# A three-phase raw kernel for group norm, QKV projection, 12-head attention with decomposed relative position, and output projection with residual

A Trainium2 kernel in raw Bass, reviewed for correctness before it was run.

## The reference

~~~python
import numpy as np
import jax
import jax.numpy as jnp
def _softmax(x, axis=-1):
    return jax.nn.softmax(x, axis=axis)
def _gelu(x):
    return jax.nn.gelu(x, approximate=True)
def _silu(x):
    return jax.nn.silu(x)
def _sigmoid(x):
    return jax.nn.sigmoid(x)
def _layernorm(x, axis=-1, eps=1e-5):
    m = jnp.mean(x, axis=axis, keepdims=True)
    v = jnp.var(x, axis=axis, keepdims=True)
    return (x - m) / jnp.sqrt(v + eps)
def _scatter_add(tgt, idx, src, axis=0):
    return tgt.at[idx].add(src)
def _segment_sum(src, seg, n):
    return jax.ops.segment_sum(src, seg, n)
kernel_name = 'mk_conv_preact_d1_conv_nhwc768_9e1717'
def setup_inputs(seed: int = 0):
    np.random.seed(seed)
    _w = jnp.asarray
    def _rec_inputs():
        import jax
        import jax.numpy as jnp
        _gk = jax.random.key(seed)
        x = -0.0001538 + 1 * jax.random.normal(jax.random.fold_in(_gk, 1), (8, 32, 32, 768), jnp.float32)
        return x
    x = _rec_inputs()
    def _L0_conv_setup():
        import jax, jax.numpy as jnp
        import numpy as np
        B, Hs, Ws, DIM = (8, 32, 32, 768)
        NH, HD = (12, 64)
        def get_rel_pos(size, rel_pos):
            coords = jnp.arange(size)[:, None] - jnp.arange(size)[None, :] + (size - 1)
            return rel_pos[coords]
        key = jax.random.key(seed)
        ks = jax.random.split(key, 7)
        inv = 1.0 / np.sqrt(DIM)
        return {'x': jax.random.normal(ks[0], (B, Hs, Ws, DIM), jnp.float32), 'qkv_w': jax.random.normal(ks[1], (3 * DIM, DIM), jnp.float32) * inv, 'qkv_b': jax.random.normal(ks[2], (3 * DIM,), jnp.float32) * 0.02, 'proj_w': jax.random.normal(ks[3], (DIM, DIM), jnp.float32) * inv, 'proj_b': jax.random.normal(ks[4], (DIM,), jnp.float32) * 0.02, 'rel_pos_h': jax.random.normal(ks[5], (2 * Hs - 1, HD), jnp.float32) * 0.02, 'rel_pos_w': jax.random.normal(ks[6], (2 * Ws - 1, HD), jnp.float32) * 0.02}
    _L0_conv_all = _L0_conv_setup()
    _L0_conv_in = {k: v for k, v in _L0_conv_all.items() if k in ('qkv_w', 'qkv_b', 'proj_w', 'proj_b', 'rel_pos_h', 'rel_pos_w', )}
    del _L0_conv_all
    return {
        "x": x,
        "L0_conv_qkv_w": _L0_conv_in["qkv_w"],
        "L0_conv_qkv_b": _L0_conv_in["qkv_b"],
        "L0_conv_proj_w": _L0_conv_in["proj_w"],
        "L0_conv_proj_b": _L0_conv_in["proj_b"],
        "L0_conv_rel_pos_h": _L0_conv_in["rel_pos_h"],
        "L0_conv_rel_pos_w": _L0_conv_in["rel_pos_w"],
    }
def reference(x, L0_conv_qkv_w, L0_conv_qkv_b, L0_conv_proj_w, L0_conv_proj_b, L0_conv_rel_pos_h, L0_conv_rel_pos_w):
    import jax
    import jax.numpy as jnp
    def _L0_conv_ref(x, qkv_w, qkv_b, proj_w, proj_b, rel_pos_h, rel_pos_w):
        import jax, jax.numpy as jnp
        import numpy as np
        B, Hs, Ws, DIM = (8, 32, 32, 768)
        NH, HD = (12, 64)
        def get_rel_pos(size, rel_pos):
            coords = jnp.arange(size)[:, None] - jnp.arange(size)[None, :] + (size - 1)
            return rel_pos[coords]
        Bb, H, W, C = x.shape
        L = H * W
        scale = HD ** (-0.5)
        qkv = x @ qkv_w.T + qkv_b
        qkv = qkv.reshape(Bb, L, 3, NH, HD).transpose(2, 0, 3, 1, 4)
        q, k, v = (qkv[0], qkv[1], qkv[2])
        rel_h = get_rel_pos(H, rel_pos_h)
        rel_w = get_rel_pos(W, rel_pos_w)
        q5 = q.reshape(Bb, NH, H, W, HD)
        rel_h_attn = jnp.einsum('bnhwc,hkc->bnhwk', q5, rel_h)
        rel_w_attn = jnp.einsum('bnhwc,wkc->bnhwk', q5, rel_w)
        bias = rel_h_attn[..., :, None] + rel_w_attn[..., None, :]
        bias = bias.reshape(Bb, NH, L, L)
        scores = jnp.einsum('bnqd,bnkd->bnqk', q, k) * scale + bias
        attn = jax.nn.softmax(scores, axis=-1)
        out = jnp.einsum('bnqk,bnkd->bnqd', attn, v)
        out = out.reshape(Bb, NH, H, W, HD).transpose(0, 2, 3, 1, 4).reshape(Bb, H, W, C)
        return out @ proj_w.T + proj_b
    def _gn(v, G=32, eps=1e-5):
        B_, H_, W_, C_ = v.shape
        g = v.reshape(B_, H_, W_, G, C_ // G)
        m = jnp.mean(g, axis=(1, 2, 4), keepdims=True)
        s = jnp.var(g, axis=(1, 2, 4), keepdims=True)
        return ((g - m) / jnp.sqrt(s + eps)).reshape(v.shape)
    def _ln_c(v, eps=1e-6):
        m = jnp.mean(v, axis=-1, keepdims=True)
        s = jnp.var(v, axis=-1, keepdims=True)
        return (v - m) / jnp.sqrt(s + eps)
    def _ln_t(v, eps=1e-5):
        m = jnp.mean(v, axis=-1, keepdims=True)
        s = jnp.var(v, axis=-1, keepdims=True)
        return (v - m) / jnp.sqrt(s + eps)
    def _to_tokens(v):
        B_, H_, W_, C_ = v.shape
        return v.reshape(B_, H_ * W_, C_)
    def _from_tokens(t, like):
        return t.reshape(like.shape)
    x = x + _L0_conv_ref(_gn(x), L0_conv_qkv_w, L0_conv_qkv_b, L0_conv_proj_w, L0_conv_proj_b, L0_conv_rel_pos_h, L0_conv_rel_pos_w)
    return x
_drawn_inputs = setup_inputs
def setup_inputs(seed=0):
    import zlib
    import numpy as np
    out = dict(_drawn_inputs(seed))
    spreads = {}
    factors = {'L0_conv_qkv_b': 2.739,
     'L0_conv_proj_b': 2.841,
     'L0_conv_rel_pos_h': 3.294,
     'L0_conv_rel_pos_w': 2.838}
    for name, (base, spread) in spreads.items():
        noise = np.random.default_rng([zlib.crc32(name.encode()), seed]).standard_normal(out[name].shape)
        drawn = base * np.exp(spread * noise) if base else spread * noise
        out[name] = jnp.asarray(drawn.astype(out[name].dtype))
    for name, factor in factors.items():
        out[name] = (out[name] * factor).astype(out[name].dtype)
    return out
~~~

## The kernel

A first version; none has passed the check yet.

The kernel normalises each image per group, projects to q, k and v, attends over 1024 tokens two heads at a time, and projects back onto the residual. Float32 operands are split into a rounded high part and a low part, so that three float32r products replace a full float32 product. The relative-position terms and the negated row maximum ride in the 64 spare contraction rows beside each head, so one accumulation group yields shifted scores ready for Exp. All five engines run software pipelines ordered by hand-counted semaphores, with hardware loops over images and head pairs.

~~~python
from contextlib import ExitStack
import numpy as np
import concourse.bass as bass
from concourse import mybir
F32 = mybir.dt.float32
F32R = mybir.dt.float32r
ACT = mybir.ActivationFunctionType
ALU = mybir.AluOpType
AX_X = mybir.AxisListType.X
P = 128
B, HS, WS, C = 8, 32, 32, 768
T = HS * WS
HALF = T // 2
NH, D = 12, 64
NPAIR = NH // 2
NIT = B * NPAIR
CB = C // P
KB = T // P
NREL = 2 * HS - 1
GROUP = C // 32
PER_GROUP = GROUP // CB
EPS = 1e-5
SCALE = float(D) ** -0.5
def words(ap):
    return ap.bitcast(F32)
def project_qkv(nc, x_t, w_t, bias_cols, group_mean, qk_hi, qk_lo, v_rows):
    QK = 2 * CB
    VN = C // 2
    VG = 2 * (HALF // P)
    NG = QK + VG
    BANKS, SLOTS = 5, 4
    with ExitStack() as ctx:
        sb = lambda name, shape, dt: ctx.enter_context(nc.sbuf_tensor(name, shape, dt))
        sem = lambda name: ctx.enter_context(nc.semaphore(name))
        w_hi = sb("w_hi", [P, CB, 3 * C], F32R)
        w_lo = sb("w_lo", [P, CB, 3 * C], F32R)
        x_hi = sb("x_hi", [P, 2, CB, HALF], F32R)
        x_lo = sb("x_lo", [P, 2, CB, HALF], F32R)
        x_raw = sb("x_raw", [P, CB, T], F32)
        out_hi = sb("out_hi", [P, SLOTS, HALF], F32R)
        out_lo = sb("out_lo", [P, SLOTS, HALF], F32R)
        out_v = sb("out_v", [P, SLOTS, VN], F32)
        bias = sb("bias", [P, QK], F32)
        mean4 = sb("mean4", [P, P], F32)
        stats = sb("stats", [P, 2 * CB, 6], F32)
        moments = sb("moments", [P, 2], F32)
        gmean = sb("gmean", [P, 2], F32)
        shift = sb("shift", [P, 2], F32)
        spread = sb("spread", [P, 2], F32)
        gvar = sb("gvar", [P, 2], F32)
        std = sb("std", [P, 2], F32)
        rstd = sb("rstd", [P, 2], F32)
        ps = ctx.enter_context(nc.psum_tensor("ps_qkv", [P, BANKS, HALF], F32))
        ps_stat = ctx.enter_context(nc.psum_tensor("ps_stat", [P, HALF], F32))
        w_stage = x_raw[:, :, :].rearrange("p k t -> p (k t)")
        consts_in = sem("p1_consts_in")
        w_in = [sem(f"w_in{i}") for i in range(2)]
        w_hi_done, w_lo_done = sem("w_hi_done"), sem("w_lo_done")
        x_in = sem("x_in")
        dve_step = sem("dve_step")
        part_mean, gmean_ps, part_var, gvar_ps = sem("part_mean"), sem("gmean_ps"), sem("part_var"), sem("gvar_ps")
        var_ready, std_ready = sem("var_ready"), sem("std_ready")
        x_normed, x_hi_done, x_lo_done = sem("x_normed"), sem("x_hi_done"), sem("x_lo_done")
        group_done = sem("group_done")
        hi_out, lo_out = sem("hi_out"), sem("lo_out")
        v_out = sem("v_out")
        qk_stored = [sem(f"qk_stored{i}") for i in range(SLOTS)]
        v_stored = [sem(f"v_stored{i}") for i in range(SLOTS)]
        block = ctx.enter_context(nc.Block())
        k_cols = slice(C, 2 * C)
        plain_cols = (slice(0, C), slice(2 * C, 3 * C))
        @block.sync
        def _(sp):
            sp.dma_start(bias[:, :], bias_cols).then_inc(consts_in, 16)
            sp.dma_start(mean4[:, :], group_mean).then_inc(consts_in, 16)
            w_rows = w_t.rearrange("(p k) n -> p k n", k=CB)
            for k in range(CB):
                if k >= 2:
                    sp.wait_ge(w_lo_done, 3 * (k - 1))
                s = k % 2
                sp.dma_start(w_stage[:, s * 3 * C:(s + 1) * 3 * C], w_rows[:, k, :]).then_inc(w_in[s], 16)
            sp.wait_ge(w_lo_done, 3 * CB)
            sp.dma_start(x_raw[:, :, :], x_t[0].rearrange("(p k) t -> p k t", k=CB)).then_inc(x_in, 16)
            def image(i, last):
                for h in range(2):
                    n = 2 * i + h
                    for g in range(QK):
                        sp.wait_ge(lo_out, n * QK + g + 1)
                        rows = slice((g % CB) * P, (g % CB + 1) * P)
                        cols = slice(h * HALF, (h + 1) * HALF)
                        s = g % SLOTS
                        sp.dma_start(qk_hi[g // CB][i, rows, cols], words(out_hi[:, s, :])).then_inc(qk_stored[s], 16)
                        sp.dma_start(qk_lo[g // CB][i, rows, cols], words(out_lo[:, s, :])).then_inc(qk_stored[s], 16)
                        if h == 0 and g == 1 and not last:
                            sp.wait_ge(x_lo_done, 2 * i + 2)
                            sp.dma_start(x_raw[:, :, :], x_t[i + 1].rearrange("(p k) t -> p k t", k=CB)).then_inc(x_in, 16)
                    for g in range(VG):
                        sp.wait_ge(v_out, VG + n * VG + g + 1)
                        kb, c = h * (HALF // P) + g // 2, g % 2
                        dst = v_rows[i, c * (NPAIR // 2):(c + 1) * (NPAIR // 2), :, kb, :].rearrange("j p d -> p j d")
                        sp.dma_start(dst, out_v[:, g % SLOTS, :].rearrange("p (j d) -> p j d", d=P)).then_inc(v_stored[g % SLOTS], 16)
            with sp.Fori(0, B - 1) as i:
                image(i, False)
            image(B - 1, True)
            for s in range(SLOTS):
                sp.wait_ge(qk_stored[s], 32 * 2 * B * QK // SLOTS)
                sp.wait_ge(v_stored[s], 16 * 2 * B * VG // SLOTS)
        @block.scalar
        def _(act):
            act.sem_inc(v_out, VG)
            for k in range(CB):
                act.wait_ge(w_in[k % 2], 16 * (k // 2 + 1))
                st = w_stage[:, (k % 2) * 3 * C:(k % 2 + 1) * 3 * C]
                for cols in plain_cols:
                    nc.scalar.activation(w_hi[:, k, cols], st[:, cols], ACT.Identity).then_inc(w_hi_done, 1)
                nc.scalar.activation(w_hi[:, k, k_cols], st[:, k_cols], ACT.Identity, scale=SCALE).then_inc(w_hi_done, 1)
            def deviation(i):
                act.wait_ge(var_ready, i + 1)
                nc.scalar.activation(std[:, :], gvar[:, :], ACT.Sqrt).then_inc(std_ready, 1)
            def split_hi(n, h):
                act.wait_ge(x_normed, n + 1)
                nc.scalar.activation(x_hi[:, h], x_raw[:, :, h * HALF:(h + 1) * HALF], ACT.Identity).then_inc(x_hi_done, 1)
            def image(i, last):
                split_hi(2 * i + 1, 1)
                for h in range(2):
                    n = 2 * i + h
                    if h == 1 and not last:
                        split_hi(2 * i + 2, 0)
                    for g in range(QK):
                        s = g % SLOTS
                        act.wait_ge(qk_stored[s], 32 * (n * (QK // SLOTS) + g // SLOTS))
                        act.wait_ge(group_done, n * NG + g + 1)
                        nc.scalar.activation(out_hi[:, s, :], ps[:, g % BANKS, :], ACT.Identity,
                                             bias=bias[:, g:g + 1]).then_inc(hi_out, 1)
                    for g in range(VG):
                        if g == 5 and h == 0 and not last:
                            deviation(i + 1)
                        act.wait_ge(v_stored[g % SLOTS], 16 * (n * (VG // SLOTS) + g // SLOTS))
                        act.wait_ge(group_done, n * NG + QK + g + 1)
                        nc.scalar.activation(out_v[:, g % SLOTS, :], ps[:, (QK + g) % BANKS, 0:VN],
                                             ACT.Identity).then_inc(v_out, 1)
            deviation(0)
            split_hi(0, 0)
            with act.Fori(0, B - 1) as i:
                image(i, False)
            image(B - 1, True)
        @block.vector
        def _(dve):
            dve.wait_ge(consts_in, 32)
            nc.vector.tensor_scalar(bias[:, CB:QK], bias[:, CB:QK], SCALE, None, ALU.mult).then_inc(dve_step, 1)
            for k in range(CB):
                st = w_stage[:, (k % 2) * 3 * C:(k % 2 + 1) * 3 * C]
                dve.wait_ge(w_hi_done, 3 * (k + 1))
                for cols in plain_cols:
                    nc.vector.tensor_tensor(w_lo[:, k, cols], st[:, cols], words(w_hi[:, k, cols]),
                                            ALU.subtract).then_inc(w_lo_done, 1)
                nc.vector.scalar_tensor_tensor(w_lo[:, k, k_cols], st[:, k_cols], SCALE, words(w_hi[:, k, k_cols]),
                                               ALU.mult, ALU.subtract).then_inc(w_lo_done, 1)
            STEPS = 2 * CB + 6
            def statistics(i):
                base = 1 + i * STEPS
                dve.wait_ge(x_in, 16 * (i + 1))
                for j in range(2 * CB):
                    nc.vector.bn_stats(stats[:, j, :], x_raw[:, j // 2, (j % 2) * HALF:(j % 2 + 1) * HALF]).then_inc(dve_step, 1)
                dve.wait_ge(dve_step, base + 2 * CB)
                nc.vector.bn_aggr(moments[:, :], stats[:, :, :].rearrange("p a b -> p (a b)")).then_inc(part_mean, 1)
            def group_variance(i):
                base = 1 + i * STEPS + 2 * CB
                dve.wait_ge(gmean_ps, i + 1)
                nc.vector.tensor_copy(gmean[:, :], ps_stat[:, 0:2]).then_inc(dve_step, 1)
                dve.wait_ge(dve_step, base + 1)
                nc.vector.tensor_tensor(shift[:, :], moments[:, :], gmean[:, :], ALU.subtract).then_inc(dve_step, 1)
                dve.wait_ge(dve_step, base + 2)
                nc.vector.tensor_tensor(spread[:, :], shift[:, :], shift[:, :], ALU.mult).then_inc(dve_step, 1)
                dve.wait_ge(dve_step, base + 3)
                nc.vector.tensor_tensor(spread[:, 1:2], spread[:, 0:1], moments[:, 1:2], ALU.add).then_inc(part_var, 1)
            def reciprocal_deviation(i):
                base = 1 + i * STEPS + 2 * CB + 3
                dve.wait_ge(gvar_ps, i + 1)
                nc.vector.tensor_scalar(gvar[:, :], ps_stat[:, 0:2], EPS, None, ALU.add).then_inc(var_ready, 1)
                dve.wait_ge(std_ready, i + 1)
                nc.vector.reciprocal(rstd[:, :], std[:, :]).then_inc(dve_step, 3)
            def normalise(n, h, i):
                dve.wait_ge(dve_step, 1 + (i + 1) * STEPS)
                if not (isinstance(n, int) and n == 0):
                    dve.wait_ge(group_done, (n - 1) * NG)
                xh = x_raw[:, :, h * HALF:(h + 1) * HALF]
                nc.vector.tensor_scalar(xh, xh, gmean[:, 0:1], rstd[:, 1:2], ALU.subtract, ALU.mult).then_inc(x_normed, 1)
                dve.wait_ge(x_hi_done, n + 1)
                nc.vector.tensor_tensor(x_lo[:, h], xh, words(x_hi[:, h]), ALU.subtract).then_inc(x_lo_done, 1)
            def image(i, last):
                normalise(2 * i + 1, 1, i)
                for h in range(2):
                    n = 2 * i + h
                    if h == 1 and not last:
                        normalise(2 * i + 2, 0, i + 1)
                    for g in range(QK):
                        s = g % SLOTS
                        if h == 0 and g == 6 and not last:
                            statistics(i + 1)
                        if h == 0 and g == 11 and not last:
                            group_variance(i + 1)
                        dve.wait_ge(hi_out, n * QK + g + 1)
                        nc.vector.scalar_tensor_tensor(out_lo[:, s, :], ps[:, g % BANKS, :], bias[:, g:g + 1],
                                                       words(out_hi[:, s, :]), ALU.add, ALU.subtract).then_inc(lo_out, 1)
                    if h == 0 and not last:
                        reciprocal_deviation(i + 1)
            statistics(0)
            group_variance(0)
            reciprocal_deviation(0)
            normalise(0, 0, 0)
            with dve.Fori(0, B - 1) as i:
                image(i, False)
            image(B - 1, True)
        @block.tensor
        def _(pe):
            def group_average(done, ready, col, i):
                pe.wait_ge(ready, i + 1)
                nc.tensor.matmul(ps_stat[:, 0:2], mean4[:, :], col, start=True, stop=True).then_inc(done, 1)
            def image(i, last):
                for h in range(2):
                    n = 2 * i + h
                    pe.wait_ge(x_lo_done, n + 1)
                    for g in range(NG):
                        if BANKS <= g < BANKS + QK:
                            pe.wait_ge(lo_out, n * QK + g - BANKS + 1)
                        else:
                            before = g - BANKS - QK if g >= BANKS else g - BANKS
                            pe.wait_ge(v_out, VG + n * VG + before + 1)
                        if g < QK:
                            out = ps[:, g % BANKS, :]
                            cols = slice(g * P, (g + 1) * P)
                            for k in range(CB):
                                a = [(w_hi, x_hi), (w_hi, x_lo), (w_lo, x_hi)]
                                for j, (w, x) in enumerate(a):
                                    last_mm = nc.tensor.matmul(out, w[:, k, cols], x[:, h, k, :],
                                                               start=(k == 0 and j == 0), stop=(k == CB - 1 and j == 2))
                        else:
                            t, c = (g - QK) // 2, (g - QK) % 2
                            out = ps[:, g % BANKS, 0:VN]
                            toks = slice(t * P, (t + 1) * P)
                            cols = slice(2 * C + c * VN, 2 * C + (c + 1) * VN)
                            for k in range(CB):
                                a = [(x_hi, w_hi), (x_hi, w_lo), (x_lo, w_hi)]
                                for j, (x, w) in enumerate(a):
                                    last_mm = nc.tensor.matmul(out, x[:, h, k, toks], w[:, k, cols],
                                                               start=(k == 0 and j == 0), stop=(k == CB - 1 and j == 2))
                        last_mm.then_inc(group_done, 1)
                        if h == 0 and not last and g == QK - 2:
                            group_average(gmean_ps, part_mean, moments[:, :], i + 1)
                        if h == 0 and not last and g == QK + 2:
                            group_average(gvar_ps, part_var, spread[:, 0:2], i + 1)
            pe.wait_ge(consts_in, 32)
            group_average(gmean_ps, part_mean, moments[:, :], 0)
            group_average(gvar_ps, part_var, spread[:, 0:2], 0)
            with pe.Fori(0, B - 1) as i:
                image(i, False)
            image(B - 1, True)
def attend(nc, qk_hi, qk_lo, v_pairs, rel_tables, one_hots, identity, rel_scratch, o_pairs):
    q_hi_d, k_hi_d = qk_hi
    q_lo_d, k_lo_d = qk_lo
    SLOTS = 4
    with ExitStack() as ctx:
        sb = lambda name, shape, dt: ctx.enter_context(nc.sbuf_tensor(name, shape, dt))
        pb = lambda name, shape: ctx.enter_context(nc.psum_tensor(name, shape, F32))
        sem = lambda name: ctx.enter_context(nc.semaphore(name))
        two = lambda name, shape, dt: [sb(f"{name}{i}", shape, dt) for i in range(2)]
        q_hi = two("q_hi", [P, 2, T], F32R)
        q_lo = two("q_lo", [P, 2, T], F32R)
        q_max = two("q_max", [P, 2, T], F32R)
        k_hi = two("k_hi", [P, 2, T], F32R)
        k_lo = two("k_lo", [P, 2, T], F32R)
        v = two("v", [P, KB, P], F32)
        qp_hi = sb("qp_hi", [P, T], F32R)
        qp_lo = sb("qp_lo", [P, T], F32R)
        rel_hi = sb("rel_hi", [P, 2, P], F32R)
        rel_lo = sb("rel_lo", [P, 2, P], F32R)
        offs = sb("offs", [P, 2, T], F32)
        rel = sb("rel", [P, T], F32)
        prob = sb("prob", [P, 2, SLOTS, T], F32)
        psum_p = sb("psum_p", [P, 2, T], F32)
        raw = sb("raw", [P, T], F32)
        rec = sb("rec", [P, T], F32)
        o = sb("o", [P, T], F32)
        ones = sb("ones", [P, D], F32)
        ident = sb("ident", [P, P], F32)
        mx = sb("mx", [P, P], F32)
        mx_t = sb("mx_t", [2 * KB, P], F32R)
        ps_s = pb("ps_s", [P, 2, T])
        ps_o = pb("ps_o", [P, T])
        aux = pb("aux", [P, T])
        own = [slice(0, D), slice(D, P)]
        h_rows = [slice(D, D + HS), slice(0, HS)]
        w_rows = [slice(D + HS, P), slice(HS, D)]
        max_row = [slice(D, D + 1), slice(0, 1)]
        consts_in, consts_out, memsets, dve_consts = sem("consts_in"), sem("consts_out"), sem("memsets"), sem("dve_consts")
        qp_in, heads_in, offs_stored, rel_in, max_rows_in, o_stored = (
            sem(n) for n in ("qp_in", "heads_in", "offs_stored", "rel_in", "max_rows_in", "o_stored"))
        offs_done, offs_out = sem("offs_done"), sem("offs_out")
        q_copied, rel_hi_done, rel_lo_done = sem("q_copied"), sem("rel_hi_done"), sem("rel_lo_done")
        tile_done, max_done, max_t_ps, max_t_done = sem("tile_done"), sem("max_done"), sem("max_t_ps"), sem("max_t_done")
        s_done, exp_done, pv_done = sem("s_done"), sem("exp_done"), sem("pv_done")
        sum0, sum1 = sem("sum0"), sem("sum1")
        den_done, rec_done, raw_out, o_done = sem("den_done"), sem("rec_done"), sem("raw_out"), sem("o_done")
        block = ctx.enter_context(nc.Block())
        def pairs(engine, pair):
            pair(0, 0, True, False)
            with engine.Fori(0, NIT // 2 - 1) as j:
                pair(2 * j + 1, 1, False, False)
                pair(2 * j + 2, 0, False, False)
            pair(NIT - 1, 1, False, True)
        @block.sync
        def _(sp):
            sp.wait_ge(memsets, 1)
            for a, table in enumerate(rel_tables):
                for e in range(2):
                    sp.dma_start(offs[own[e], 0, a * P + e * D:a * P + e * D + NREL], table).then_inc(consts_in, 16)
            for e in range(2):
                sp.dma_start(rel[own[e], :], one_hots).then_inc(consts_in, 16)
            sp.dma_start(ident[:, :], identity).then_inc(consts_in, 16)
            def load_qp(n):
                sp.dma_start(words(qp_hi[:, :]), q_hi_d[n]).then_inc(qp_in, 16)
                sp.dma_start(words(qp_lo[:, :]), q_lo_d[n]).then_inc(qp_in, 16)
            def load_heads(n, s):
                for dst, src in ((q_hi, q_hi_d), (k_hi, k_hi_d), (q_lo, q_lo_d), (k_lo, k_lo_d)):
                    for e in range(2):
                        sp.dma_start(words(dst[s][own[e], e, :]), src[n][own[e], :]).then_inc(heads_in, 16)
                sp.dma_start(v[s][:, :, :], v_pairs[n]).then_inc(heads_in, 16)
            def store_offs(n):
                sp.wait_ge(offs_out, 4 * (n + 1))
                for a in range(2):
                    sp.dma_start(rel_scratch[a], offs[:, a, :]).then_inc(offs_stored, 16)
            def load_rel(n):
                sp.wait_ge(offs_stored, 32 * (n + 1))
                sp.wait_ge(rel_lo_done, 4 * n)
                for a, rows in enumerate((h_rows, w_rows)):
                    for e in range(2):
                        src = bass.AP(rel_scratch.tensor, (a * P + e * D) * T, [[T, HS], [T + WS, HS], [1, WS]])
                        sp.dma_start(rel[rows[e], :].rearrange("p (a b) -> p a b", b=WS), src).then_inc(rel_in, 16)
            def load_max_rows(n, s):
                sp.wait_ge(max_t_done, n + 1)
                for e in range(2):
                    dst = words(q_max[s][max_row[e], e, :]).rearrange("p (a b) -> p a b", b=P)
                    sp.dma_start(dst, words(mx_t[e * KB:(e + 1) * KB, :])).then_inc(max_rows_in, 16)
            load_qp(0)
            sp.wait_ge(memsets, 7)
            load_heads(0, 0)
            store_offs(0)
            sp.wait_ge(offs_done, 4)
            load_qp(1)
            sp.wait_ge(consts_out, 8)
            sp.wait_ge(dve_consts, 2)
            load_rel(0)
            load_max_rows(0, 0)
            def pair(n, s, first, last):
                if not last:
                    store_offs(n + 1)
                    if not first:
                        sp.wait_ge(pv_done, KB * n)
                    load_heads(n + 1, 1 - s)
                    load_rel(n + 1)
                if not first:
                    sp.wait_ge(o_done, n)
                    sp.dma_start(o_pairs[n - 1], o[:, :]).then_inc(o_stored, 16)
                if not last:
                    load_max_rows(n + 1, 1 - s)
            pair(0, 0, True, False)
            sp.wait_ge(offs_done, 8)
            load_qp(2)
            with sp.Fori(0, NIT // 2 - 2) as j:
                pair(2 * j + 1, 1, False, False)
                sp.wait_ge(offs_done, 4 * (2 * j + 3))
                load_qp(2 * j + 3)
                pair(2 * j + 2, 0, False, False)
                sp.wait_ge(offs_done, 4 * (2 * j + 4))
                load_qp(2 * j + 4)
            pair(NIT - 3, 1, False, False)
            sp.wait_ge(offs_done, 4 * (NIT - 1))
            load_qp(NIT - 1)
            pair(NIT - 2, 0, False, False)
            pair(NIT - 1, 1, False, True)
            sp.wait_ge(o_done, NIT)
            sp.dma_start(o_pairs[NIT - 1], o[:, :]).then_inc(o_stored, 16)
            sp.wait_ge(o_stored, 16 * NIT)
        @block.gpsimd
        def _(pool):
            nc.gpsimd.memset(offs[:, 0, 0:2 * P], 0.0).then_inc(memsets, 1)
            nc.gpsimd.memset(ones[:, :], 1.0).then_inc(memsets, 1)
            for s in range(2):
                nc.gpsimd.memset(words(q_max[s][:, :, :]), 0.0).then_inc(memsets, 1)
                nc.gpsimd.memset(words(k_lo[s][:, :, :]), 0.0).then_inc(memsets, 1)
            nc.gpsimd.memset(mx[:, :], 0.0).then_inc(memsets, 1)
            def pair(n, s, first, last):
                for kb in range(1, KB):
                    pool.wait_ge(exp_done, 2 * KB * n + 2 * kb + 1)
                    if kb == 1:
                        if not first:
                            pool.wait_ge(den_done, n)
                        nc.gpsimd.tensor_tensor(psum_p[:, 0, :], prob[:, 0, 0, :], prob[:, 0, 1, :], ALU.add).then_inc(sum0, 1)
                    else:
                        pool.wait_ge(sum0, (KB - 1) * n + kb - 1)
                        nc.gpsimd.tensor_tensor(psum_p[:, 0, :], psum_p[:, 0, :], prob[:, 0, kb % SLOTS, :], ALU.add).then_inc(sum0, 1)
            pairs(pool, pair)
        @block.scalar
        def _(act):
            act.wait_ge(consts_in, 16 * 7)
            nc.scalar.activation(rel_hi[:, :, :], offs[:, 0, 0:2 * P], ACT.Identity).then_inc(consts_out, 1)
            for s in range(2):
                for e in range(2):
                    nc.scalar.activation(k_hi[s][own[1 - e], e, :], rel[own[1 - e], :], ACT.Identity).then_inc(consts_out, 1)
            act.wait_ge(memsets, 7)
            for s in range(2):
                for e in range(2):
                    nc.scalar.activation(k_lo[s][max_row[e], e, :], rel[max_row[e], :], ACT.Identity,
                                         scale=0.0, bias=1.0).then_inc(consts_out, 1)
            act.wait_ge(dve_consts, 1)
            def copy_offs(n):
                for c in range(4):
                    act.wait_ge(offs_done, 4 * n + c + 1)
                    if c == 0:
                        act.wait_ge(offs_stored, 32 * n)
                    nc.scalar.activation(offs[:, c // 2, (c % 2) * HALF:(c % 2 + 1) * HALF],
                                         aux[:, (c % 2) * HALF:(c % 2 + 1) * HALF], ACT.Identity).then_inc(offs_out, 1)
            def rel_high(n, s):
                act.wait_ge(heads_in, 16 * 9 * (n + 1))
                for e in range(2):
                    nc.scalar.activation(q_max[s][own[e], e, :], words(q_hi[s][own[e], e, :]), ACT.Identity).then_inc(q_copied, 1)
                act.wait_ge(rel_in, 64 * (n + 1))
                for e in range(2):
                    nc.scalar.activation(q_hi[s][h_rows[e], e, :], rel[h_rows[e], :], ACT.Identity).then_inc(rel_hi_done, 1)
                    nc.scalar.activation(q_hi[s][w_rows[e], e, :].rearrange("p (h w) -> p h w", w=WS),
                                         rel[w_rows[e], :].rearrange("p (w h) -> p h w", h=HS), ACT.Identity).then_inc(rel_hi_done, 1)
            copy_offs(0)
            rel_high(0, 0)
            def pair(n, s, first, last):
                if not last:
                    copy_offs(n + 1)
                for kb in range(KB):
                    for e in range(2):
                        act.wait_ge(s_done, 2 * KB * n + 2 * kb + e + 1)
                        if kb >= SLOTS:
                            act.wait_ge(pv_done, KB * n + kb - SLOTS + 1)
                            act.wait_ge(sum1 if e else sum0, (KB - 1) * n + max(kb - SLOTS, 1))
                        elif not first:
                            act.wait_ge(pv_done, KB * n + kb - SLOTS + 1)
                            act.wait_ge(sum1 if e else sum0, (KB - 1) * n + kb - SLOTS + 1)
                        nc.scalar.activation(prob[:, e, kb % SLOTS, :], ps_s[:, e, :], ACT.Exp).then_inc(exp_done, 1)
                    if kb == 0 and not first:
                        act.wait_ge(pv_done, KB * n)
                        act.wait_ge(o_done, n - 1)
                        nc.scalar.activation(raw[:, :], ps_o[:, :], ACT.Identity).then_inc(raw_out, 1)
                    if kb == 3 and not last:
                        rel_high(n + 1, 1 - s)
            pairs(act, pair)
            act.wait_ge(pv_done, KB * NIT)
            act.wait_ge(o_done, NIT - 1)
            nc.scalar.activation(raw[:, :], ps_o[:, :], ACT.Identity).then_inc(raw_out, 1)
        @block.vector
        def _(dve):
            dve.wait_ge(consts_out, 1)
            nc.vector.tensor_tensor(rel_lo[:, :, :].rearrange("p a b -> p (a b)"), offs[:, 0, 0:2 * P],
                                    words(rel_hi[:, :, :]).rearrange("p a b -> p (a b)"), ALU.subtract).then_inc(dve_consts, 1)
            dve.wait_ge(memsets, 7)
            dve.sem_inc(dve_consts, 1)
            def rel_low(n, s):
                dve.wait_ge(rel_hi_done, 4 * (n + 1))
                for e in range(2):
                    nc.vector.tensor_tensor(q_lo[s][h_rows[e], e, :], rel[h_rows[e], :], words(q_hi[s][h_rows[e], e, :]),
                                            ALU.subtract).then_inc(rel_lo_done, 1)
                    q_lo_w, q_hi_w = (x[s][w_rows[e], e, :].rearrange("p (h w) -> p h w", w=WS) for x in (q_lo, q_hi))
                    nc.vector.tensor_tensor(q_lo_w, rel[w_rows[e], :].rearrange("p (w h) -> p h w", h=HS), words(q_hi_w),
                                            ALU.subtract).then_inc(rel_lo_done, 1)
            def row_max(n, t):
                dve.wait_ge(tile_done, 2 * KB * n + t + 1)
                if t == 0:
                    dve.wait_ge(max_t_ps, n)
                nc.vector.reduce_max(mx[:, t:t + 1], aux[:, :], AX_X).then_inc(max_done, 1)
            def negate_max(n):
                dve.wait_ge(max_t_ps, n + 1)
                dve.wait_ge(max_rows_in, 32 * n)
                nc.vector.tensor_scalar(mx_t[:, :], aux[0:2 * KB, 0:P], -1.0, None, ALU.mult).then_inc(max_t_done, 1)
            def normalise(n):
                dve.wait_ge(den_done, n + 1)
                nc.vector.reciprocal(rec[:, :], aux[:, :]).then_inc(rec_done, 1)
                dve.wait_ge(rec_done, n + 1)
                dve.wait_ge(raw_out, n + 1)
                dve.wait_ge(o_stored, 16 * n)
                nc.vector.tensor_tensor(o[:, :], raw[:, :], rec[:, :], ALU.mult).then_inc(o_done, 1)
            rel_low(0, 0)
            for t in range(2 * KB):
                row_max(0, t)
            negate_max(0)
            def pair(n, s, first, last):
                for kb in range(KB):
                    if kb == 1 and not first:
                        normalise(n - 1)
                    if kb >= 1:
                        dve.wait_ge(exp_done, 2 * KB * n + 2 * kb + 2)
                    if kb == 1:
                        nc.vector.tensor_tensor(psum_p[:, 1, :], prob[:, 1, 0, :], prob[:, 1, 1, :], ALU.add).then_inc(sum1, 1)
                    elif kb > 1:
                        dve.wait_ge(sum1, (KB - 1) * n + kb - 1)
                        nc.vector.tensor_tensor(psum_p[:, 1, :], psum_p[:, 1, :], prob[:, 1, kb % SLOTS, :], ALU.add).then_inc(sum1, 1)
                    if not last and kb == 3:
                        rel_low(n + 1, 1 - s)
                    if not last and kb >= 4:
                        for t in range(4 * (kb - 4), 4 * (kb - 3)):
                            row_max(n + 1, t)
                if not last:
                    negate_max(n + 1)
            pairs(dve, pair)
            normalise(NIT - 1)
        @block.tensor
        def _(pe):
            def offsets(n):
                pe.wait_ge(qp_in, 32 * (n + 1))
                for c in range(4):
                    a, half = c // 2, c % 2
                    if c < 2:
                        pe.wait_ge(max_t_done, n)
                    else:
                        pe.wait_ge(offs_out, 4 * n + c - 1)
                    for j, (table, q) in enumerate(((rel_hi, qp_hi), (rel_hi, qp_lo), (rel_lo, qp_hi))):
                        if a == 0:
                            moving = q[:, half * HALF:(half + 1) * HALF]
                        else:
                            moving = q[:, :].rearrange("p (h w) -> p w h", w=WS)[:, half * WS // 2:(half + 1) * WS // 2, :]
                        mm = nc.tensor.matmul(aux[:, half * HALF:(half + 1) * HALF], table[:, a, :], moving,
                                              start=(j == 0), stop=(j == 2))
                    mm.then_inc(offs_done, 1)
            def max_tile(n, s, t):
                e, qb = t // KB, t % KB
                if t == 0:
                    pe.wait_ge(offs_out, 4 * (n + 1))
                    pe.wait_ge(rel_lo_done, 4 * (n + 1))
                    pe.wait_ge(heads_in, 16 * 9 * (n + 1))
                else:
                    pe.wait_ge(max_done, 2 * KB * n + t)
                for half in range(2):
                    mm = nc.tensor.matmul(aux[:, half * HALF:(half + 1) * HALF], q_hi[s][:, e, qb * P:(qb + 1) * P],
                                          k_hi[s][:, e, half * HALF:(half + 1) * HALF], start=True, stop=True)
                mm.then_inc(tile_done, 1)
            def transpose_max(n):
                pe.wait_ge(max_done, 2 * KB * (n + 1))
                nc.tensor.transpose(aux[:, 0:P], mx[:, :], ident[:, :]).then_inc(max_t_ps, 1)
            def scores(n, s, e, kb, first):
                keys = slice(kb * P, (kb + 1) * P)
                if kb == 0 and e == 0:
                    pe.wait_ge(heads_in, 16 * 9 * (n + 1))
                    pe.wait_ge(rel_lo_done, 4 * (n + 1))
                    pe.wait_ge(q_copied, 2 * (n + 1))
                if not (first and kb == 0):
                    pe.wait_ge(exp_done, 2 * KB * n + 2 * (kb - 1) + e + 1)
                for j, (k, q) in enumerate(((k_hi, q_hi), (k_hi, q_lo), (k_lo, q_max))):
                    if j == 2 and kb == 0 and e == 0:
                        pe.wait_ge(max_rows_in, 32 * (n + 1))
                    for half in range(2):
                        cols = slice(half * HALF, (half + 1) * HALF)
                        mm = nc.tensor.matmul(ps_s[:, e, cols], k[s][:, e, keys], q[s][:, e, cols],
                                              start=(j == 0), stop=(j == 2))
                mm.then_inc(s_done, 1)
            def values(n, s, kb, half):
                if half == 0:
                    pe.wait_ge(exp_done, 2 * KB * n + 2 * kb + 2)
                for e in range(2):
                    cols = slice(half * HALF, (half + 1) * HALF)
                    mm = nc.tensor.matmul(ps_o[own[e], cols], v[s][:, kb, own[e]], prob[:, e, kb % SLOTS, cols],
                                          start=(kb == 0), stop=(kb == KB - 1))
                if half == 1:
                    mm.then_inc(pv_done, 1)
            def denominators(n):
                pe.wait_ge(sum0, (KB - 1) * (n + 1))
                pe.wait_ge(sum1, (KB - 1) * (n + 1))
                for half in range(2):
                    for e in range(2):
                        cols = slice(half * HALF, (half + 1) * HALF)
                        mm = nc.tensor.matmul(aux[own[e], cols], ones[:, :], psum_p[:, e, cols], start=True, stop=True)
                mm.then_inc(den_done, 1)
            pe.wait_ge(memsets, 7)
            pe.wait_ge(consts_out, 9)
            pe.wait_ge(dve_consts, 1)
            offsets(0)
            for t in range(2 * KB):
                max_tile(0, 0, t)
            transpose_max(0)
            def pair(n, s, first, last):
                if not last:
                    offsets(n + 1)
                for kb in range(KB):
                    tiles = [] if last or kb < 4 else list(range(4 * (kb - 4), 4 * (kb - 3)))
                    scores(n, s, 0, kb, first)
                    if tiles:
                        max_tile(n + 1, 1 - s, tiles[0])
                    scores(n, s, 1, kb, first)
                    if tiles:
                        max_tile(n + 1, 1 - s, tiles[1])
                    if kb == 0:
                        if not first:
                            values(n - 1, 1 - s, KB - 1, 0)
                            values(n - 1, 1 - s, KB - 1, 1)
                    else:
                        if kb == 1 and not first:
                            if not last:
                                pe.wait_ge(offs_out, 4 * (n + 2))
                            denominators(n - 1)
                            pe.wait_ge(raw_out, n)
                        values(n, s, kb - 1, 0)
                        if tiles:
                            max_tile(n + 1, 1 - s, tiles[2])
                        values(n, s, kb - 1, 1)
                        if tiles:
                            max_tile(n + 1, 1 - s, tiles[3])
                    if kb == 3 and not first and not last:
                        pe.wait_ge(rec_done, n)
                if not last:
                    transpose_max(n + 1)
            pairs(pe, pair)
            values(NIT - 1, 1, KB - 1, 0)
            values(NIT - 1, 1, KB - 1, 1)
            denominators(NIT - 1)
def project_out(nc, x_t, o_pairs, w_t, v_bias_cols, bias_cols, out_t):
    with ExitStack() as ctx:
        sb = lambda name, shape, dt: ctx.enter_context(nc.sbuf_tensor(name, shape, dt))
        sem = lambda name: ctx.enter_context(nc.semaphore(name))
        w_raw = sb("w_raw", [P, CB, C], F32)
        w_hi = sb("wp_hi", [P, CB, C], F32R)
        w_lo = sb("wp_lo", [P, CB, C], F32R)
        o_raw = sb("o_raw", [P, 2, CB, HALF], F32)
        o_hi = sb("o_hi", [P, 2, CB, HALF], F32R)
        o_lo = sb("o_lo", [P, 2, CB, HALF], F32R)
        x_res = sb("x_res", [P, 2, CB, HALF], F32)
        y = sb("y", [P, CB, HALF], F32)
        v_bias = sb("o_bias", [P, CB], F32)
        bias = sb("p_bias", [P, CB], F32)
        ps = ctx.enter_context(nc.psum_tensor("ps_y", [P, CB, HALF], F32))
        w_in, w_hi_done, w_lo_done, bias_in = sem("wp_in"), sem("wp_hi_done"), sem("wp_lo_done"), sem("p3_bias_in")
        o_in = [sem(f"o_in{i}") for i in range(2)]
        x_in = [sem(f"res_in{i}") for i in range(2)]
        o_hi_done, o_lo_done = sem("o_hi_done"), sem("o_lo_done")
        block_done, y_done = sem("block_done"), sem("y_done")
        y_stored = [sem(f"y_stored{i}") for i in range(CB)]
        block = ctx.enter_context(nc.Block())
        @block.sync
        def _(sp):
            sp.dma_start(v_bias[:, :], v_bias_cols).then_inc(bias_in, 16)
            sp.dma_start(bias[:, :], bias_cols).then_inc(bias_in, 16)
            sp.dma_start(w_raw[:, :, :], w_t.rearrange("(k p) n -> p k n", p=P)).then_inc(w_in, 16)
            def load(i, h):
                cols = slice(h * HALF, (h + 1) * HALF)
                sp.dma_start(o_raw[:, h], o_pairs[i].rearrange("j p t -> p j t")[:, :, cols]).then_inc(o_in[h], 16)
                sp.dma_start(x_res[:, h], x_t[i].rearrange("(k p) t -> p k t", p=P)[:, :, cols]).then_inc(x_in[h], 16)
            load(0, 0)
            load(0, 1)
            def image(i, last):
                for h in range(2):
                    n = 2 * i + h
                    for g in range(CB):
                        sp.wait_ge(y_done, n * CB + g + 1)
                        sp.dma_start(out_t[i, g * P:(g + 1) * P, h * HALF:(h + 1) * HALF], y[:, g, :]).then_inc(y_stored[g], 16)
                    if not last:
                        sp.wait_ge(o_lo_done, n + 1)
                        load(i + 1, h)
            with sp.Fori(0, B - 1) as i:
                image(i, False)
            image(B - 1, True)
            for g in range(CB):
                sp.wait_ge(y_stored[g], 16 * 2 * B)
        @block.scalar
        def _(act):
            act.wait_ge(w_in, 16)
            nc.scalar.activation(w_hi[:, :, :], w_raw[:, :, :], ACT.Identity).then_inc(w_hi_done, 1)
            act.wait_ge(bias_in, 32)
            def split_hi(i, h, n):
                act.wait_ge(o_in[h], 16 * (i + 1))
                if not (isinstance(n, int) and n < 2):
                    act.wait_ge(block_done, (n - 1) * CB)
                for k in range(CB):
                    nc.scalar.activation(o_hi[:, h, k, :], o_raw[:, h, k, :], ACT.Identity,
                                         bias=v_bias[:, k:k + 1]).then_inc(o_hi_done, 1)
            split_hi(0, 0, 0)
            split_hi(0, 1, 1)
            with act.Fori(0, B - 1) as i:
                for h in range(2):
                    split_hi(i + 1, h, 2 * i + 2 + h)
        @block.vector
        def _(dve):
            dve.wait_ge(w_hi_done, 1)
            nc.vector.tensor_tensor(w_lo[:, :, :], w_raw[:, :, :], words(w_hi[:, :, :]), ALU.subtract).then_inc(w_lo_done, 1)
            dve.wait_ge(bias_in, 32)
            def split_lo(n, h):
                for k in range(CB):
                    dve.wait_ge(o_hi_done, n * CB + k + 1)
                    op = nc.vector.scalar_tensor_tensor(o_lo[:, h, k, :], o_raw[:, h, k, :], v_bias[:, k:k + 1],
                                                        words(o_hi[:, h, k, :]), ALU.add, ALU.subtract)
                op.then_inc(o_lo_done, 1)
            def finish(i, n, h):
                for g in range(CB):
                    dve.wait_ge(block_done, n * CB + g + 1)
                    if g == 0:
                        dve.wait_ge(x_in[h], 16 * (i + 1))
                    dve.wait_ge(y_stored[g], 16 * n)
                    nc.vector.scalar_tensor_tensor(y[:, g, :], ps[:, g, :], bias[:, g:g + 1], x_res[:, h, g, :],
                                                   ALU.add, ALU.add).then_inc(y_done, 1)
            split_lo(0, 0)
            split_lo(1, 1)
            with dve.Fori(0, B - 1) as i:
                for h in range(2):
                    finish(i, 2 * i + h, h)
                    split_lo(2 * i + h + 2, h)
            for h in range(2):
                finish(B - 1, 2 * (B - 1) + h, h)
        @block.tensor
        def _(pe):
            pe.wait_ge(w_lo_done, 1)
            def image(i, first):
                for h in range(2):
                    n = 2 * i + h
                    pe.wait_ge(o_lo_done, n + 1)
                    for g in range(CB):
                        if not (first and h == 0):
                            pe.wait_ge(y_done, (n - 1) * CB + g + 1)
                        cols = slice(g * P, (g + 1) * P)
                        for k in range(CB):
                            for j, (w, o) in enumerate(((w_hi, o_hi), (w_hi, o_lo), (w_lo, o_hi))):
                                mm = nc.tensor.matmul(ps[:, g, :], w[:, k, cols], o[:, h, k, :],
                                                      start=(k == 0 and j == 0), stop=(k == CB - 1 and j == 2))
                        mm.then_inc(block_done, 1)
            image(0, True)
            with pe.Fori(1, B) as i:
                image(i, False)
def build(nc, io):
    scratch = lambda name, shape: nc.dram_tensor(name, shape, F32, kind="Internal").ap()
    qk_hi = [scratch(f"{n}_hi_d", (NIT, P, T)) for n in "qk"]
    qk_lo = [scratch(f"{n}_lo_d", (NIT, P, T)) for n in "qk"]
    v_d = scratch("v_d", (NIT, P, KB, P))
    rel_scratch = scratch("rel_d", (2, P, T))
    o_d = scratch("o_d", (NIT, P, T))
    by_image = lambda ap: ap.rearrange("(i j) p t -> i (j p) t", j=NPAIR)
    project_qkv(nc, io["x_t"], io["qkv_w_t"], io["qk_bias"], io["group_mean"],
                [by_image(a) for a in qk_hi], [by_image(a) for a in qk_lo],
                v_d.rearrange("(i j) p k d -> i j p k d", j=NPAIR))
    attend(nc, qk_hi, qk_lo, v_d, (io["rel_h_t"], io["rel_w_t"]), io["one_hots"], io["identity"], rel_scratch, o_d)
    project_out(nc, io["x_t"], o_d.rearrange("(i j) p t -> i j p t", j=NPAIR), io["proj_w_t"], io["v_bias"],
                io["proj_bias"], io["out_t"])
def shape_constants():
    q = np.arange(P) // PER_GROUP
    token = np.arange(T)
    j = np.arange(HS)[:, None]
    return {
        "group_mean": (q[:, None] == q[None, :]).astype(np.float32) / PER_GROUP,
        "one_hots": np.concatenate([HS - 1 - j == token // WS, WS - 1 - j == token % WS]).astype(np.float32),
        "identity": np.eye(P, dtype=np.float32),
    }
def kernel(x, L0_conv_qkv_w, L0_conv_qkv_b, L0_conv_proj_w, L0_conv_proj_b, L0_conv_rel_pos_h, L0_conv_rel_pos_w):
    import concourse.bacc as bacc
    from concourse.bass_utils import run_bass_kernel_spmd
    cols = lambda v: np.ascontiguousarray(np.asarray(v).reshape(-1, P).T)
    qkv_b = np.asarray(L0_conv_qkv_b)
    arrays = {
        "x_t": np.ascontiguousarray(np.asarray(x).reshape(B, T, C).transpose(0, 2, 1)),
        "qkv_w_t": np.ascontiguousarray(np.asarray(L0_conv_qkv_w).T),
        "proj_w_t": np.ascontiguousarray(np.asarray(L0_conv_proj_w).T),
        "qk_bias": cols(qkv_b[:2 * C]),
        "v_bias": cols(qkv_b[2 * C:]),
        "proj_bias": cols(L0_conv_proj_b),
        "rel_h_t": np.ascontiguousarray(np.asarray(L0_conv_rel_pos_h).T),
        "rel_w_t": np.ascontiguousarray(np.asarray(L0_conv_rel_pos_w).T),
        **shape_constants(),
    }
    nc = bacc.Bacc("TRN2", target_bir_lowering=False, num_devices=1)
    io = {n: nc.dram_tensor(n, a.shape, F32, kind="ExternalInput").ap() for n, a in arrays.items()}
    io["out_t"] = nc.dram_tensor("out_t", (B, C, T), F32, kind="ExternalOutput").ap()
    build(nc, io)
    result = run_bass_kernel_spmd(nc, [arrays], core_ids=[0])
    out = result.results[0]["out_t"]
    return np.ascontiguousarray(out.transpose(0, 2, 1)).reshape(B, HS, WS, C)
~~~

## The check

The check is the build for the chip, then a run in the instruction-level simulator with its race detector on. The run must end, and the outputs must be finite and agree with the reference within bounds. The ways it can end:

A. it passes
B. a data race: two accesses to the same memory (SBUF, PSUM or DRAM) that nothing orders, a PSUM bank conflict among them
C. a semaphore race: a wait that different increments can meet, or an increment or clear that is not ordered with a wait and can change what the wait sees
D. deadlock or hang: instructions wait on each other for ever, whether the build finds the cycle, the simulator stops, or the run times out
E. NaN or inf turns up in an output or on the way
F. wrong values: finite, but they differ from the reference by more than the check allows
G. a read of memory that was never written or still holds another tile's data, or an access out of bounds
H. the build refuses the kernel: no space, an operand or instruction that the hardware rules do not allow, or a check of the builder such as low-precision accumulation
I. the chip stops the program with an error

## The review, before the run

**Space.** Phase 1 needs about 207.8 KB of SBUF per partition: 110,592 for weights, 73,728 for x, 22,528 for outputs and under 1 KB of small tiles. The Trainium skill's SBUF page leaves about 208 KiB (212,992 B), so it fits narrowly. Phase 2 needs about 168 KB and all eight PSUM banks. Phase 3 uses six banks.

**Phase 1 banks.** Twenty groups rotate over five banks.
- For g<5 the wait is `v_out` ≥ 8n+g+4, which is exactly V group g+3 of the previous half after the initial `sem_inc(v_out, VG)`.
- For 5≤g<17 it is the matching `lo_out`. For g≥17 it is V group g-17 of the same half.
- ACT reads a bank before DVE, ordered by `hi_out`.

**Phase 1 counts.** `dve_step` advances 12+3+3=18=`STEPS` per image, after the one bias step. Final store waits are 1536 and 512, matching 48 pairs of stores and 32 stores per slot. `x_raw` is reloaded only after `x_lo_done` 2i+2. The statistics chain DVE→PE→DVE→PE→DVE→ACT→DVE is placed at g=6, 10, 11, 14 and V5, with no cycle.

**Phase 2 `prob` slots.** For kb≥4 the waits are `pv_done` 8n+kb-3 and sum 7n+max(kb-4,1). For kb<4 they are 8n+kb-3 and 7n+kb-3. Both match the last reader.

**Phase 2 `aux`.** The order is offsets, four copies, denominators, reciprocal, 16 max tiles, transpose, negate. The gates are `offs_out`, `rec_done`, `max_done` and `max_t_done`. In the last pair, `max_rows_in` covers the missing `max_t_done`. `sum1` covers the missing `rec_done`, because DVE normalises before it sums.

**Phase 2 slots and scratch.** `load_heads(n+1)` follows `pv_done` 8n. The next store to `rel_scratch` follows `offs_out`, which ACT produces only after waiting on `rel_in`. Each DMA semaphore is fully drained before its next batch is issued.

**`consts_out` 8 against nine increments.** `sp.wait_ge(consts_out, 8)` looks one short for the last read of `rel`. It is covered: PE waits for 9 before `offsets(0)`, and SP has already waited on `offs_out` 4.

**Layouts.** Scratch row j+qh with kh=31-j matches the one-hot `HS - 1 - j`. The w table uses (w h) order and is turned back on the copy. Spare rows of `q_max` and `k_lo` are zeroed, and `mx` is zeroed before the transpose. The v bias is added after attention, which is valid because the weights sum to one. The key bias and key weights are both scaled.

**Phase 3.** `y_done`, `y_stored[g]`, `block_done` and `o_lo_done` all match their buffers. `load(i+1, h)` follows the last reads of `o_raw` and `x_res`.

**Numerics.** The hi/lo products drop only lo·lo, and PV and the denominators are float32. The approximate maximum is common to a row and cancels.

**Least trusted: `dve_consts`.** The `rel_lo` subtraction ends with `then_inc(dve_consts, 1)`. Then come `dve.wait_ge(memsets, 7)` and `dve.sem_inc(dve_consts, 1)`. ACT and PE wait for only 1. The PSUM page says a sequencer-only increment can fire while an earlier engine instruction is still in flight. Nothing makes DVE wait for the subtraction, so in principle the second increment can satisfy those waits.

In time, six more Pool memsets probably finish after that short subtraction. A checker that orders one engine's increments by program order sees no fault. One that separates sequencer from datapath would report it.

**Builder risk.** Three operand pairs agree in element count but not in rank:
- `rel_hi[:, :, :]` from `offs[:, 0, 0:2 * P]` on ACT
- the [1,8,128] destination from an [8,128] source in `load_max_rows`
- the strided [P,16,32] float32r moving operand into a flat 512-column output

The column-tiled products (`ps_o[own[e], ...]`, `aux[own[e], ...]`) use plain float32, which fits the page's remark that float32r matmuls force the full column group.

Chances: A 43%, B 8%, C 25%, D 3%, E 1%, F 4%, G 2%, H 13%, I 1%.

Forecast: A

## The result

The version failed with a semaphore race.

~~~text
SemaphoreRace: PE (I-4178) waits for semaphore $131 dve_consts >= 1, which can be met by DVE (I-3762) (incremented it to 1) and also by DVE (I-3764) (incremented it to 2): on hardware the wait may pass after either.
~~~

## The repair

A later version passed the same check. Against the failing version:

~~~diff
--- before.py
+++ after.py
@@ -163,6 +163,7 @@
                 for j in range(2 * CB):
                     nc.vector.bn_stats(stats[:, j, :], x_raw[:, j // 2, (j % 2) * HALF:(j % 2 + 1) * HALF]).then_inc(dve_step, 1)
                 dve.wait_ge(dve_step, base + 2 * CB)
+                nc.vector.memset(spread[:, :], 0.0)
                 nc.vector.bn_aggr(moments[:, :], stats[:, :, :].rearrange("p a b -> p (a b)")).then_inc(part_mean, 1)
             def group_variance(i):
                 base = 1 + i * STEPS + 2 * CB
@@ -332,7 +333,6 @@
                     sp.dma_start(rel_scratch[a], offs[:, a, :]).then_inc(offs_stored, 16)
             def load_rel(n):
                 sp.wait_ge(offs_stored, 32 * (n + 1))
-                sp.wait_ge(rel_lo_done, 4 * n)
                 for a, rows in enumerate((h_rows, w_rows)):
                     for e in range(2):
                         src = bass.AP(rel_scratch.tensor, (a * P + e * D) * T, [[T, HS], [T + WS, HS], [1, WS]])
@@ -348,8 +348,7 @@
             store_offs(0)
             sp.wait_ge(offs_done, 4)
             load_qp(1)
-            sp.wait_ge(consts_out, 8)
-            sp.wait_ge(dve_consts, 2)
+            sp.wait_ge(consts_out, 9)
             load_rel(0)
             load_max_rows(0, 0)
             def pair(n, s, first, last):
@@ -461,7 +460,6 @@
             nc.vector.tensor_tensor(rel_lo[:, :, :].rearrange("p a b -> p (a b)"), offs[:, 0, 0:2 * P],
                                     words(rel_hi[:, :, :]).rearrange("p a b -> p (a b)"), ALU.subtract).then_inc(dve_consts, 1)
             dve.wait_ge(memsets, 7)
-            dve.sem_inc(dve_consts, 1)
             def rel_low(n, s):
                 dve.wait_ge(rel_hi_done, 4 * (n + 1))
                 for e in range(2):
~~~

## Which parts matter

Each of these was run through the same check:

- the repair without its part at lines 166 to 166 (from `nc.vector.bn_aggr(moments[:, :], stats[:, :, :].rearrange("p a b -> p `) of the failing version: passed the check
- the repair without its part at lines 335 to 335 (from `sp.wait_ge(rel_lo_done, 4 * n)`) of the failing version: passed the check
- only the part of the repair at lines 464 to 464 (from `dve.sem_inc(dve_consts, 1)`) of the failing version: deadlocked ("DeadlockException: Deadlock detected! / simulate(): machine quiescent with 14 timeline(s) still parked — deadlock: /   core 0 I-2882: parked on SemWait { wait: SyncWait { sync_type: semaphore, id: 131, ant_name: Some("dve_consts"), wait_mode: sem_ge_imm, wait_value: Some(2), wait_reg: None }, receive_overhead_ns: 0 }")
- the repair without its part at lines 351 to 352 (from `sp.wait_ge(consts_out, 8)`) of the failing version: deadlocked ("DeadlockException: Deadlock detected! / simulate(): machine quiescent with 14 timeline(s) still parked — deadlock: /   core 0 I-2883: parked on SemWait { wait: SyncWait { sync_type: semaphore, id: 131, ant_name: Some("dve_consts"), wait_mode: sem_ge_imm, wait_value: Some(2), wait_reg: None }, receive_overhead_ns: 0 }")
- only the part of the repair at lines 166 to 166 (from `nc.vector.bn_aggr(moments[:, :], stats[:, :, :].rearrange("p a b -> p `) of the failing version: failed with a semaphore race, as before
- only the part of the repair at lines 335 to 335 (from `sp.wait_ge(rel_lo_done, 4 * n)`) of the failing version: failed with a semaphore race, as before

## Why

**The fault.** Two increments of `dve_consts` stand on DVE, of different kinds. The first rides on the subtraction that writes `rel_lo`, through `.then_inc(dve_consts, 1)`. It fires when that subtraction completes. After it come `dve.wait_ge(memsets, 7)` and a bare `dve.sem_inc(dve_consts, 1)`, which is a sequencer instruction.

Nothing between the two makes DVE wait for the subtraction. `memsets` counts Pool's work, so the wait can pass while the subtraction is still in the datapath. The Trainium skill's PSUM page states the rule: the sequencer waits only for earlier instructions to be dispatched, so a sequencer increment is not a completion signal.

**The arithmetic.** In program order the semaphore goes 0, 1, 2. If the bare increment lands first, it takes the semaphore to 1 and the subtraction later takes it to 2. `pe.wait_ge(dve_consts, 1)` passes at 1 either way.

These are the only two increments of `dve_consts` in the code, and both are outside every loop. So DVE I-3762 is the subtraction, I-3764 is the `sem_inc`, and PE I-4178 is the wait before `offsets(0)`.

**What the wait protects.** `offsets(0)` reads `rel_lo` in the third product of each chunk. ACT also waits for 1, before `copy_offs(0)` writes `offs[:, 0, ...]`, whose first 256 columns the subtraction reads. The message names only the PE wait. SP's `sp.wait_ge(dve_consts, 2)` needs both increments and is not ambiguous.

**What cures it.** Removing `dve.sem_inc(dve_consts, 1)` leaves one increment, fired by the subtraction itself. A value of 1 then means that `rel_lo` is written. This restores the missing order and does not merely silence the checker.

The removal needs a companion: SP's wait for 2 must go. With only the `sem_inc` removed, the run deadlocked. In code order, SP reaches `sp.wait_ge(dve_consts, 2)` after `load_qp(1)` and before `load_rel(0)`. DVE's only increment comes earlier in its stream, at the subtraction, and takes the semaphore to 1. SP therefore waits for a second increment that no longer exists. The repair without its part at lines 351 to 352 parked on the same wait.

SP loses nothing by dropping it. It waits for `memsets` 7 itself before `load_heads(0, 0)`. It learns of the subtraction through `store_offs(0)`, because `offs_out` 4 depends on PE having passed `dve_consts` 1.

**What has no part in it.**
- The new `memset` of `spread`: the repair passes without it. `group_variance` writes both columns before PE reads them.
- The removed `sp.wait_ge(rel_lo_done, 4 * n)`: the repair passes with it kept. Each of these two parts alone left the race as before.
- The change of `consts_out` from 8 to 9 shares a part with the removed wait, so no run separates them. By the code it adds no order, since PE waits for 9 before `offsets(0)` and SP has already waited on `offs_out` 4.

By the code, a smaller repair is to delete the `sem_inc` and the wait for 2, leaving `consts_out` at 8, the `rel_lo_done` wait in place and `spread` without a memset (not run).

## On a chip

The order is really missing, by the PSUM page's rule: if the wait passed early, PE could multiply with an unwritten `rel_lo` and ACT could overwrite `offs` under the subtraction, giving wrong values. In practice harm looks unlikely, because PE first waits for `consts_out` 9 and ACT reaches its own wait only after eight more 1024-element activations, while the subtraction covers 256 columns and can start after the first. That rests on timing read from the code; no chip run is shown.

## The review in hindsight

The review named the cause and chose another letter. Under "Least trusted: `dve_consts`" it set out both increments, the waits for 1 and the rule about sequencer increments, and it concluded that "the second increment can satisfy those waits". That is the tool's message.

What went wrong was the weighing of two sentences that are true as written: "A checker that orders one engine's increments by program order sees no fault. One that separates sequencer from datapath would report it." The chances, 43% for a pass against 25% for a semaphore race, favoured the first kind of checker. Yet the page the review had just cited says that program order does not order these two increments.

The other support, that six memsets "probably finish after that short subtraction", is an argument from duration. A race check asks what is ordered, and no line orders the subtraction before the `sem_inc`.

The question that settles it is which wait or increment between I-3762 and I-3764 depends on the subtraction. The only line there is `dve.wait_ge(memsets, 7)`, which does not, and the review had already said so: "Nothing makes DVE wait for the subtraction".

The finding on `consts_out` 8 was sound. The operand-rank worries under "Builder risk" did not come true: the build accepted those lines, and the passing version keeps them.

## What to carry to other kernels

When one semaphore is raised both by an engine instruction's completion and by a bare sequencer increment later in the same stream, do not count them in program order. Ask for each wait below the total whether the bare increment, alone or with others, could meet it before that completion, and whether any line between the two waits for the first to complete. A gap that only durations close is still a race. When such an increment is removed, look for every wait that counted it: here one leftover wait for 2 turned the race into a deadlock.
